# A change to a kernel

A Trainium2 kernel in raw Bass. Each change is traced through the code before it is run; then its result is given, and at the end why.

## The inputs

The reference program's inputs, by name, type and shape:

~~~text
x: float32 [6250, 64]
src: int32 [206250]
dst: int32 [206250]
edge_type_8: int32 [206250]
edge_weight: float32 [206250]
L0_gnn_conv_W: float32 [4, 64, 64]
L0_gnn_conv_b: float32 [4, 64]
L0_gnn_att_W: float32 [4, 1, 128]
L0_gnn_conv_nw: float32 [4, 64]
L0_gnn_conv_nb: float32 [4, 64]
L0_gnn_hid_W: float32 [4, 64, 64]
L0_gnn_hid_b: float32 [4, 64]
L0_gnn_hid_nw: float32 [4, 64]
L0_gnn_hid_nb: float32 [4, 64]
L1_gnn_head_w: float32 [64]
L1_gnn_head_b: float32 [1]
L1_gnn_tail_w: float32 [64]
L1_gnn_tail_b: float32 [1]
L1_gnn_rel_w: float32 [8]
L2_gnn_W1_root: float32 [64, 64]
L2_gnn_W1_rel: float32 [64, 64]
L2_gnn_b1: float32 [64]
L2_gnn_W2_root: float32 [64, 64]
L2_gnn_W2_rel: float32 [64, 64]
L2_gnn_b2: float32 [64]
~~~

## The kernel

This version passes the check below. Parts that the changes do not touch are left out, as marked.

~~~python
from contextlib import ExitStack
import concourse.bass as bass
from concourse import mybir
F32 = mybir.dt.float32
BF16 = mybir.dt.bfloat16
U8 = mybir.dt.uint8
FP8 = mybir.dt.float8e4
I32 = mybir.dt.int32
U16 = mybir.dt.uint16
ALU = mybir.AluOpType
ACT = mybir.ActivationFunctionType
AX = mybir.AxisListType.X
P = 128
# ... lines 14 to 33 left out
HI = H1 * H2
# ... lines 35 to 37 left out
KC = 64
# ... lines 39 to 42 left out
NDB = NRB // 2
UC = 8
GU = KC // UC
HC = 2 * UC
HS = P // HC
# ... lines 48 to 51 left out
BODY = 4
# ... lines 53 to 75 left out
def gnn(nc, x_in, src, dst, etype, eweight, conv_W, conv_b, att_W, conv_nw, conv_nb, hid_W, hid_b, hid_nw, hid_nb,
        head_w, head_b, tail_w, tail_b, rel_w, W1_root, W1_rel, b1, W2_root, W2_rel, b2, out):
    with ExitStack() as ctx:
        def sb(name, shape, dt=F32):
            return ctx.enter_context(nc.sbuf_tensor(name, shape, dt))
        def sem(name):
            return ctx.enter_context(nc.semaphore(name))
# ... lines 83 to 103 left out
        space = sb("space", [P, 41388])
# ... lines 105 to 120 left out
        table = sb("table", [P, 3, HI], BF16)
# ... lines 122 to 154 left out
        byte_of = sb("byte_of", [P, 1])
# ... lines 156 to 191 left out
        w_keep = view(3456, 3 * NRB * KC // 2, BF16).rearrange("p (t k c) -> p t k c", k=3, c=HC)
# ... lines 193 to 195 left out
        cw = space[:, at:at + 5 * P].bitcast(BF16).rearrange("p (h x) -> p h x", h=2); at += 5 * P
        ohlo = space[:, at:at + HC * P].bitcast(BF16).rearrange("p (r s a e) -> p r s a e", r=2, a=P, e=2); at += HC * P
        ohhi = space[:, at:at + HC * NB].bitcast(BF16).rearrange("p (r s a e) -> p r s a e", r=2, a=NB, e=2); at += HC * NB
        ohw = space[:, at:at + 3 * HC * NB].bitcast(BF16).rearrange("p (r k s a e) -> p r k s a e", r=2, k=3, a=NB, e=2); at += 3 * HC * NB
        adj = space[:, at:at + NP // 2].bitcast(U8).rearrange("p (h a s) -> p h a s", h=2, s=P); at += NP // 2
        hi_both = space[:, at:at + HC * NB].bitcast(BF16).rearrange("p (r s a e) -> p r s a e", r=2, a=NB, e=2); at += HC * NB
# ... lines 202 to 233 left out
        keylo = share(6780, KCOL * P // 2, BF16).rearrange("p (k a) -> p k a", a=P)
        keyhi = share(1920, KCOL * NRB // 2, BF16).rearrange("p (k a) -> p k a", a=NRB)
        at = 1920 + KCOL * NRB // 2
        keyf = share(at, KCOL); at += KCOL
        keyi = share(at, 2 * KCOL, I32).rearrange("p (s k) -> p s k", s=2); at += 2 * KCOL
        keyb = share(at, KCOL, BF16).rearrange("p (s k) -> p s k", s=2); at += KCOL
        sum_scan = share(3840, TF)
        upto = share(at, P // 2, BF16); at += P // 2
        every = share(at, P // 2, BF16); at += P // 2
        present = share(at, NRB // 2, BF16); at += NRB // 2
        onesc = share(at, NRB); at += NRB
        run = share(at, 4 * NRB).rearrange("p (s b) -> p s b", s=4); at += 4 * NRB
        assert at <= 3840
        rec8 = recs.bitcast(U8).rearrange("p (b e) -> p b e", e=4 * KC)
        rec_lo, rec_hi = rec8[:, :, 0:KC], rec8[:, :, KC:2 * KC]
        rec_dst = recs.bitcast(U16).rearrange("p (b e) -> p b e", e=2 * KC)[:, :, KC:2 * KC]
        psum = ctx.enter_context(nc.psum_tensor("psum", [P, 8, 512], F32))
        pb = [psum[:, i, :] for i in range(8)]
        tb = [pb[6], pb[7]]
        thirds = [psum[:, i, 0:3 * F].rearrange("p (k f) -> p f k", k=3) for i in range(2)]
        memz = sem("memz"); padz = sem("padz"); padded = sem("padded"); loaded = sem("loaded")
        consts = sem("consts"); identz = sem("identz")
        low_ready = sem("low_ready"); low_psum = sem("low_psum"); low_copied = sem("low_copied")
        low_stored = sem("low_stored")
        rows_ready = sem("rows_ready")
        w_psum = sem("w_psum")
        bb_psum = sem("bb_psum"); bb_copied = sem("bb_copied")
        tile_row = sem("tile_row"); drows = sem("drows"); rp_ready = sem("rp_ready"); rp_psum = sem("rp_psum")
        rp_copied = sem("rp_copied"); rp_stored = sem("rp_stored"); rp_loaded = sem("rp_loaded")
        en_psum = sem("en_psum")
        tile_saved = sem("tile_saved")
        bc_loaded = [sem(f"bc_loaded{h}") for h in range(OR)]
        oh_made = sem("oh_made"); oh_saved = [sem(f"oh_saved{h}") for h in range(OR)]
        xt_init = sem("xt_init"); heads_found = sem("heads_found"); ety_loaded = sem("ety_loaded")
        x_ready = sem("x_ready"); xt_psum = sem("xt_psum"); xt_copied = sem("xt_copied")
        pq_psum = sem("pq_psum"); table_ready = sem("table_ready"); spread_ready = sem("spread_ready")
        heads_done = sem("heads_done"); heads_loaded = sem("heads_loaded"); heads_zero = sem("heads_zero")
        oh_loaded = [sem(f"oh_loaded{h}") for h in range(OR)]
        pick_psum = sem("pick_psum"); pick_read = sem("pick_read")
        last_ready = sem("last_ready"); row_psum = sem("row_psum"); crow_ready = sem("crow_ready")
        col_psum = sem("col_psum")
        logit_ready = sem("logit_ready"); exp_ready = sem("exp_ready")
        scan_ready = sem("scan_ready"); scan_stored = sem("scan_stored"); ends_gathered = [sem(f"ends_gathered{g}") for g in range(len(PARTS))]
        var_ready = sem("var_ready"); std_ready = sem("std_ready")
        mm_psum = sem("mm_psum"); mm_read = sem("mm_read"); part_ready = sem("part_ready"); part_psum = sem("part_psum"); part_read = sem("part_read"); xin_zero = sem("xin_zero")
        x_stored = sem("x_stored")
        rel_w_ready = sem("rel_w_ready"); x_back = sem("x_back")
        square_me = sem("square_me"); squared = sem("squared"); next_ready = sem("next_ready"); next_loaded = sem("next_loaded"); half_ready = sem("half_ready"); counted = sem("counted"); pe_ok = sem("pe_ok"); sp_ok = sem("sp_ok"); digits_ready = sem("digits_ready")
        out_stored = sem("out_stored"); link_done = sem("link_done")
        at_psum = sem("at_psum"); at_read = sem("at_read")
        enc_ready = sem("enc_ready"); enc_stored = sem("enc_stored"); rec_stored = sem("rec_stored")
        keyz = sem("keyz"); key_loaded = sem("key_loaded"); key_onehot = sem("key_onehot"); key_psum = sem("key_psum")
        key_present = sem("key_present"); run_psum = sem("run_psum"); slot_ready = sem("slot_ready"); slot_psum = sem("slot_psum")
        rec_rows = sem("rec_rows"); lo_rows = sem("lo_rows"); hi_rows = sem("hi_rows")
        code_psum = sem("code_psum"); code_read = sem("code_read")
# ... lines 289 to 295 stand in the diff
        adj_stored = [sem("adj_stored0"), sem("adj_stored1")]
        acc_zero = sem("acc_zero"); split_ready = sem("split_ready"); adj_loaded = [sem("adj_loaded0"), sem("adj_loaded1")]
        cast_act = sem("cast_act"); cast_dve = sem("cast_dve"); applied = sem("applied"); row_ready = sem("row_ready")
        place_ready = sem("place_ready"); placed = sem("placed"); merged = sem("merged")
        NXG = -(-NB // 4)
        NMG = -(-NB // 8)
        NLOAD = 28
        ENDS_PER = 16 * HI
        block = ctx.enter_context(nc.Block())
        def node_dram(a):
            n = (NB - 1) * P
            return a[0:n, :].rearrange("(j p) f -> p j f", p=P), a[n:N, :]
        @block.sync
        def _(sp):
            sp.wait_ge(padz, 2)
            for k, (pad, full) in enumerate(pads):
                sp.dma_start(pad[0:E].rearrange("(a b) -> a b", a=125), full.rearrange("(a b) -> a b", a=125)).then_inc(padded, 16)
                fill = padi[0:10, 0:111] if k != 1 else starts[0:10, 0:37]
                if k == 1:
                    for q in range(3):
                        sp.dma_start(pad[E + q * 370:E + q * 370 + 370].rearrange("(a b) -> a b", a=10), fill).then_inc(padded, 16)
                elif k == 3:
                    sp.dma_start(pad[E:EP].rearrange("(a b) -> a b", a=10), fill.bitcast(F32)).then_inc(padded, 16)
                else:
                    sp.dma_start(pad[E:EP].rearrange("(a b) -> a b", a=10), fill).then_inc(padded, 16)
            whole, tail = node_dram(x_in)
            sp.wait_ge(memz, 3)
            sp.dma_start(X[:, 0:NB - 1, :], whole).then_inc(loaded, 16)
            sp.dma_start(X[0:LAST, NB - 1, :], tail).then_inc(loaded, 16)
            for i, a in enumerate([conv_nw, conv_nb, hid_nw, hid_nb]):
                sp.dma_start(norms[:, i, :, :].rearrange("p l f -> p (l f)"),
                             a.rearrange("l f -> (l f)").partition_broadcast(P)).then_inc(loaded, 16)
            sp.dma_start(relw[:, :], rel_w.partition_broadcast(P)).then_inc(loaded, 16)
            with nc.allow_non_contiguous_dma(reason="columns of a few words"):
                for l in range(LAYERS):
                    sp.dma_start(attw[:, l, :], att_W[l, 0, :].rearrange("(h o) -> o h", h=2)).then_inc(loaded, 16)
                sp.dma_start(convw[:, :, 0:F], conv_W.rearrange("l o f -> o l f")).then_inc(loaded, 16)
                sp.dma_start(convw[:, :, F], conv_b.rearrange("l o -> o l")).then_inc(loaded, 16)
                sp.dma_start(hidw[:, :, 0:F], hid_W.rearrange("l o f -> o l f")).then_inc(loaded, 16)
                sp.dma_start(hidw[:, :, F], hid_b.rearrange("l o -> o l")).then_inc(loaded, 16)
                for i, (r, rel, b) in enumerate([(W1_root, W1_rel, b1), (W2_root, W2_rel, b2)]):
                    sp.dma_start(rootw[:, i, :], r).then_inc(loaded, 16)
                    sp.dma_start(biases[:, i, :], b.partition_broadcast(P)).then_inc(loaded, 16)
                    sp.dma_start(relsw[:, i, :], rel).then_inc(loaded, 16)
                for i, (w, b) in enumerate([(head_w, head_b), (tail_w, tail_b)]):
                    sp.dma_start(uv[0:F, LAYERS, i:i + 1], w.unsqueeze(1)).then_inc(loaded, 16)
                    sp.dma_start(uv[F:F + 1, LAYERS, i:i + 1], b.unsqueeze(1)).then_inc(loaded, 16)
                sp.wait_ge(padded, 16 * 10)
                for tile, pad in ((srcFi, src_pad), (dstFi, dst_pad)):
                    sp.dma_start(tile, pad.rearrange("(p t) -> p t", t=TF)).then_inc(loaded, 16)
                sp.dma_start(prevc[1:P, :], dst_pad.rearrange("(p t) -> p t", t=TF)[0:P - 1, TF - 1:TF]).then_inc(loaded, 16)
            with nc.allow_non_contiguous_dma(reason="the first edge of every tile"):
                sp.dma_start(base_i, dst_pad[0:TT * P].rearrange("(t e) -> t e", e=P)[:, 0:1].rearrange("t a -> a t")).then_inc(tile_row, 16)
            sp.wait_ge(keyz, 1)
# ... lines 350 to 407 left out
            for k in range(LAYERS):
# ... lines 409 to 413 left out
                if k == 0:
                    sp.wait_ge(slot_ready, 1)
                    with nc.allow_non_contiguous_dma(reason="columns of halves of blocks"):
                        for table, halves in ((slot_rec, half_rec), (slot_dst, half_dst)):
                            for b in range(2):
                                for w in range(2):
                                    sp.dma_start(halves[KC * b:KC * b + KC, w:NRB:2], table[KC * w:KC * w + KC, b:NRB:2]).then_inc(half_moved, 16)
# ... lines 421 to 447 left out
            def codes_in(n):
                sp.wait_ge(w_stored if n else codes_stored, 16 if n else 64)
                for h in range(2):
                    sp.dma_start(cw[:, h, 0:codes_of[n]], cw_d[n, h, :, 0:codes_of[n]]).then_inc(cw_loaded[h], 16)
            def store_counts(i, h, b, last=False):
                for q, (lo, hi) in enumerate(STORES):
                    sp.wait_ge(adj_made, i * (4 * GU) + ((2 * h + b + 1) * GU + (0 if last else q)))
# ... lines 455 to 458 left out
            def pair(n, i, h, more=True):
                if n == 0:
                    store_counts(i, h, 0)
                if more:
                    sp.wait_ge(hot_ready, i * (2 * HS) + (n * NDB * HS + (h + 1) * HS))
                    sp.sem_inc(sp_ok, 1)
                    at = slice(2 * i + h + 2, 2 * i + h + 3) if isinstance(i, int) else bass.ds(i * 2 + (h + 2), 1)
                    sp.dma_start(cw[:, h, 0:codes_of[n]], cw_d[n, at, :, 0:codes_of[n]].rearrange("d p x -> (d p) x")).then_inc(cw_loaded[h], 16)
# ... lines 467 to 510 left out
        def _(pool):
# ... lines 512 to 544 left out
            def gather_chunks(out, table, each, lo=0, hi=NRB):
                for b in range(lo, hi):
                    nc.gpsimd.indirect_dma_start(out=out[:, b * each:(b + 1) * each], out_offset=None, in_=table,
                                                 in_offset=bass.IndirectOffsetOnAxis(ap=half_rec[:, b:b + 1], axis=0)).then_inc(
                                                     rec_rows if table is rec_d else weight_rows[b // 8], 16)
# ... lines 550 to 587 left out
        def _(act):
# ... lines 589 to 601 left out
                    nc.scalar.copy(xT[0:F, j * P:j * P + n], tb[(turned[0] - 1) % 2][0:F, 0:n]).then_inc(xt_copied, 1)
            copy_xt(0, NB)
            act.wait_ge(half_ready, 1)
            act.wait_ge(bb_copied, 4)
            for j in range(NB):
                if j >= 1:
                    act.wait_ge(counted, j)
                nc.scalar.activation(signs, base_bc, ACT.Sign, bias=gath[:, j:j + 1], scale=-1.0,
                                     accum_out=small[:, 0, j:j + 1]).then_inc(counted, 1)
            act.wait_ge(rp_copied, 1)
            nc.scalar.dma_start(rowptr_d[0:NP].rearrange("(j p) -> j p", p=P), rowbox[0:NB, 0, :]).then_inc(rp_stored, 16)
            nc.scalar.dma_start(rowptr_d[NP:NP + 1].unsqueeze(0), ones_row[0:1, 0:1]).then_inc(rp_stored, 16)
            act.wait_ge(rp_stored, 32)
            nc.scalar.dma_start(rowbox[0:NB, 1, :], rowptr_d[1:NP + 1].rearrange("(j p) -> j p", p=P)).then_inc(rp_loaded, 16)
            nc.scalar.dma_start(rowbox[0:HI, 2, 0:LO], rowptr_d[0:LO * HI].rearrange("(a p) -> a p", p=LO)).then_inc(rp_loaded, 16)
            asked = [0]
            rooted = [0]
            def square(lo, hi):
                asked[0] += 1
                act.wait_ge(square_me, asked[0])
                nc.scalar.activation(SQ[:, lo:hi, :], V[:, lo:hi, :], ACT.Square, scale=DOWN ** 0.5).then_inc(squared, 1)
            def root(lo, hi):
                rooted[0] += 1
                act.wait_ge(var_ready, rooted[0])
                nc.scalar.activation(small[:, 1, lo:hi], small[:, 0, lo:hi], ACT.Sqrt, bias=epsb[:, 0:1],
                                     scale=1.0 / F).then_inc(std_ready, 1)
            def root_all():
                square(0, NB)
                root(0, NB)
            for k in range(LAYERS):
                act.wait_ge(logit_ready, k + 1)
                nc.scalar.activation(peF, peF, ACT.Exp).then_inc(exp_ready, 1)
                if k == 1:
                    act.wait_ge(rec_rows, 16 * NRB)
                    nc.scalar.copy(lo_row.rearrange("p (b e) -> p b e", e=KC), rec_lo).then_inc(lo_rows, 1)
                    for g in range(CODES):
                        n = min(8, NDB - 8 * (g // 2)) * P
                        at = (g // 2) * 8 * P
                        act.wait_ge(code_psum, g + 1)
                        nc.scalar.copy((loT if g % 2 == 0 else hiT)[:, at:at + n], pb[g % 4].bitcast(BF16)[:, 0:n]).then_inc(code_read, 1)
                for g, part in enumerate(PARTS):
                    square(*part)
                    if g:
                        square(*PARTS[g - 1])
                    root(*part)
                    if g:
                        root(*PARTS[g - 1])
                    copy_xt(*part)
                    if g and k < LAYERS - 1:
                        copy_xt(*PARTS[g - 1])
                square(*PARTS[-1])
                root(*PARTS[-1])
                if k < LAYERS - 1:
                    copy_xt(*PARTS[-1])
            root_all()
# ... lines 657 to 662 stand in the diff
                for k in range(2 * GU):
                    b, c = k // GU, (k % GU) * UC
                    if unit:
                        u = i * (4 * GU) + (n * NDB * 2 * GU + h * 2 * GU + k + 1)
                        if n == 0:
                            if k % GU == 0 and not (fixed and i == 0 and h == 0):
                                act.wait_ge(adj_stored[b], i * (32 * len(STORES)) + 16 * len(STORES) * h)
                            act.wait_ge(adj_psum, u)
                            nc.scalar.copy(adj16[:, b, :, c:c + UC],
                                           psum[:, k % 2, 0:UC * NB].rearrange("p (s a) -> p a s", a=NB)).then_inc(adj_made, 1)
                        act.wait_ge(wgt_psum, u)
                        if k == 0 and (n or not fixed or 2 * i + h > 1):
# ... lines 675 to 680 stand in the diff
                    if mix and k == MIXED_OF[n]:
                        if n or not fixed or 2 * i + h > 1:
                            act.wait_ge(slot_rows, D - 1)
                        act.wait_ge(mixed, D)
                        nc.scalar.copy(rowT[:, 1 - h, :], pb[6][:, 0:2 * P]).then_inc(rowt_ready, 1)
            def weighted_sum(n):
                pair(n, 0, 0, mix=False, put=False)
                pair(n, 0, 1, put=False)
                with act.Fori(1, NDB // 2) as i:
                    for h in range(2):
                        pair(n, i, h)
                pair(n, NDB // 2, 0)
                pair(n, NDB // 2, 1, unit=False)
# ... lines 694 to 699 stand in the diff
                if before >= 2 or n:
                    act.wait_ge(applied, q * 4 + (n * NRB + r - 1))
                if load:
                    act.wait_ge(adj_loaded[r % 2], q * 32 + 16 * (n * (NRB // 2) + r // 2 + 1))
                    nc.scalar.copy(adjb[:, r % 2, 0:HALF], adj8[:, r % 2, 0:HALF]).then_inc(cast_act, 1)
            for n in range(2):
                if n == 0:
                    for h in range(2):
                        act.wait_ge(adj_stored[h], 16 * len(STORES) * NDB)
                copy_xt(0, NB)
                for r in range(4):
                    block_step(n, 0, r, r)
                with act.Fori(1, NRB // 4) as q:
                    for r in range(4):
                        block_step(n, q, r, 4)
                for r in range(2):
                    block_step(n, NRB // 4, r, 4)
                if n:
                    root_all()
            weighted_sum(1)
            root_all()
        @block.tensor
        def _(pe):
            pe.wait_ge(identz, 2)
            pe.wait_ge(loaded, 16 * NLOAD)
            for l in range(LAYERS):
                mm = nc.tensor.matmul(pb[4][0:F + 1, 2 * l:2 * l + 2], convw[:, l, :], attw[:, l, :], start=True, stop=True)
            for l in range(LAYERS):
                mm = nc.tensor.transpose(pb[5][0:F + 1, l * F:(l + 1) * F], hidw[:, l, :], ident[0:F, 0:F])
            for l in range(2):
                mm = nc.tensor.transpose(pb[5][0:F, (LAYERS + l) * F:(LAYERS + l + 1) * F], rootw[:, l, :], ident[0:F, 0:F])
            for l in range(2):
                mm = nc.tensor.transpose(pb[4][0:F, 128 + l * F:128 + (l + 1) * F], relsw[:, l, :], ident[0:F, 0:F])
            mm.then_inc(w_psum, 1)
            pe.wait_ge(low_ready, 1)
            for c in range(TF // TC):
                if c >= 2:
                    pe.wait_ge(low_copied, c - 1)
                nc.tensor.transpose(tb[c % 2][0:TC, 0:P], srcF[:, c * TC:(c + 1) * TC], ident[:, :]).then_inc(low_psum, 1)
            pe.wait_ge(low_copied, TF // TC)
            pe.wait_ge(rows_ready, 1)
            for g in range(4):
                nc.tensor.matmul(pb[g][:, 0:TT // 4], ones_row[0:1, :], base_f[:, g * (TT // 4):(g + 1) * (TT // 4)],
                                 start=True, stop=True).then_inc(bb_psum, 1)
            turned = [0]
            def turn(lo, hi):
                for j0 in range(lo, hi, 4):
                    turned[0] += 1
                    if turned[0] > 2:
                        pe.wait_ge(xt_copied, turned[0] - 2)
                    for j in range(j0, min(j0 + 4, hi)):
                        mm = nc.tensor.transpose(tb[(turned[0] - 1) % 2][0:F, (j - j0) * P:(j - j0 + 1) * P], X[:, j, :], ident[:, :])
                    mm.then_inc(xt_psum, 1)
                pe.wait_ge(xt_copied, turned[0])
# ... lines 754 to 793 left out
            def chunk_from(rows, h):
                for b in range(NBK):
                    for t in range(PB):
                        c = (b * PB + t) * P
                        for r in range(3):
                            mm = nc.tensor.matmul(pb[(h % 2) * NBK + b][:, t * HI:(t + 1) * HI], rows[:, h, c:c + P].bitcast(FP8),
                                                  table[:, r, :], start=(r == 0), stop=(r == 2))
# ... lines 801 to 874 left out
                nc.tensor.matmul(pb[5][:, 256:256 + NRB], every, present, start=True, stop=True).then_inc(run_psum, 1)
                pe.wait_ge(slot_ready, 1)
                nc.tensor.matmul(pb[5][:, 384:384 + NRB], ones_row[0:1, :], slot_dst[0:1, :], start=True, stop=True).then_inc(slot_psum, 1)
            def codes():
                pe.wait_ge(lo_rows, 1)
                pe.wait_ge(hi_rows, 1)
                for g in range(CODES):
                    if g >= 4:
                        pe.wait_ge(code_read, g - 3)
                    row = lo_row if g % 2 == 0 else hi_row
                    for q in range(8 * (g // 2), min(8 * (g // 2) + 8, NDB)):
                        mm = nc.tensor.transpose(pb[g % 4].bitcast(BF16)[:, (q % 8) * P:(q % 8 + 1) * P], row[:, q * P:(q + 1) * P], ident_bf[:, :])
                    mm.then_inc(code_psum, 1)
                pe.wait_ge(code_read, CODES)
            def weights():
                for q in range(NWT):
                    pe.wait_ge(weight_rows[q], 16 * (min(8 * q + 8, NRB) - 8 * q))
                    if q >= 4:
                        pe.wait_ge(wt_split, q - 3)
                    for j in range(4 * q, min(4 * q + 4, NDB)):
                        mm = nc.tensor.transpose(pb[q % 4][:, (j - 4 * q) * P:(j - 4 * q + 1) * P], wrow[:, j * P:(j + 1) * P], ident[:, :])
                    mm.then_inc(wt_psum, 1)
                pe.wait_ge(wt_split, NWT)
            pe.wait_ge(bb_copied, 4)
            transpose_x(0)
            pe.wait_ge(xt_init, 2)
            scalars(0)
            for k in range(LAYERS):
                if k == 0:
                    first_pick()
                else:
                    pick(k)
                if k == 0:
                    carries(0)
                carries(2 * k + 1)
                if k == 0:
                    slots()
                if k == 1:
                    codes()
                if k == 2:
                    weights()
                tail_of_layer(k)
            transpose_x(2 * LAYERS)
            scalars(LAYERS)
            pick(LAYERS)
            for n in range(1, 4):
                carries(2 * LAYERS + n, back=int(n == 2))
            def products_of_unit(n, i, h, k, more=None):
                u = i * (4 * GU) + (n * NDB * 2 * GU + h * 2 * GU + k + 1)
                hot = i * (2 * HS) + (n * NDB * HS + h * HS + k // 2 + 1)
                early = k if n + i + h == 0 else 2
                if more is not None:
                    u = more * BODY + u
                    hot = more * (BODY // 2) + hot
# ... lines 929 to 934 stand in the diff
                    if more is not None:
                        pe.sem_inc(pe_ok, 1)
                    for c in range(UC):
                        col = (k % 2) * UC + c
                        mm = nc.tensor.matmul(psum[:, k % 2, c * NB:(c + 1) * NB], ohlo[:, ring, col // 2, :, col % 2],
                                              hi_both[:, ring, col // 2, :, col % 2], start=True, stop=True)
                    mm.then_inc(adj_psum, 1)
                if k % 2 == 0:
                    pe.wait_ge(hot_ready, hot)
                if early >= 2:
                    pe.wait_ge(wgt_made, u - 2)
                if more is not None:
                    pe.sem_inc(pe_ok, 1)
                for c in range(UC):
                    col = (k % 2) * UC + c
                    for r in range(3):
                        for w in range(2):
                            lo, hi = KC * w, KC * w + KC
                            mm = nc.tensor.matmul(psum[:, 2 + 2 * (k % 2) + w, c * NB:(c + 1) * NB], ohlo[lo:hi, ring, col // 2, :, col % 2],
                                                  ohw[lo:hi, ring, r, col // 2, :, col % 2], start=(r == 0), stop=(r == 2))
                mm.then_inc(wgt_psum, 1)
            def spots(n, i, h):
                D = i * 2 + (n * NDB + h)
                pe.wait_ge(slots_copied, D - 1)
                pe.wait_ge(spot_ready, D - 1)
                for b in range(2):
                    there = pb[7][:, (2 + b) * P:(3 + b) * P]
                    mm = nc.tensor.matmul(there[0:F, :], slots2[:, h, b, :], spot[:, h, b, :], start=True, stop=True)
                mm.then_inc(spotted, 1)
            def before_blocks(n, i, h):
                D = i * 2 + (n * NDB + h)
                if n == 0 and 2 <= D + 1 < NDB:
                    pe.wait_ge(pair_step, 5 * (D + 1) + 1)
                pe.wait_ge(wgt_made, i * (4 * GU) + (n * NDB * 2 * GU + h * 2 * GU))
                if n or 2 * i + h > 1:
                    pe.wait_ge(rowt_ready, D - 1)
            def blocks_of_pair(h, lo, hi):
                for a in range(lo, hi):
                    half = F * (a % 2)
                    mm = nc.tensor.matmul(pb[6][half:half + F, 0:2 * P], X[:, a, :], A[:, 1 - h, a, :], start=(a < 2), stop=(a >= NB - 2))
                if hi == NB:
                    mm.then_inc(mixed, 1)
            def rows_of_slots(n, i, h, put):
                D = i * 2 + (n * NDB + h)
                pe.wait_ge(rowt_ready, D)
                if put:
                    pe.wait_ge(summed, D - 1)
                for b in range(2):
                    mm = nc.tensor.matmul(pb[7][:, b * F:(b + 1) * F], rowT[:, 1 - h, b * P:(b + 1) * P], fold[:, :], start=True, stop=True)
                mm.then_inc(slot_rows, 1)
            def looped_pair(n, i, h, unit=True, mix=True, put=True):
                for k in range(FIRST):
                    if unit:
                        products_of_unit(n, i, h, k)
# ... lines 989 to 994 left out
                if unit:
                    with pe.Fori(0, (2 * GU - FIRST) // BODY) as more:
# ... lines 997 to 1002 left out
            def pair(n, i, h, unit=True, mix=True, put=True):
                if n == 0:
                    looped_pair(n, i, h, unit, mix, put)
                    return
                for k in range(2 * GU):
                    if unit:
# ... lines 1009 to 1024 left out
            def weighted_sum(n):
# ... lines 1026 to 1034 left out
                pair(n, NDB // 2, 1, unit=False)
                pair(n, NDB // 2 + 1, 0, unit=False, mix=False)
# ... lines 1037 to 1082 left out
        def _(dve):
# ... lines 1084 to 1096 left out
            nc.vector.tensor_scalar(ident[:, :], iota_row[:, 0:P], iota_col[:, 0:1], None, ALU.is_equal).then_inc(identz, 2)
# ... lines 1098 to 1104 left out
            link(nc.vector.tensor_tensor(cont[:, 1:TF], zF[:, 1:TF], zF[:, 0:TF - 1], ALU.is_equal))
            link(nc.vector.tensor_tensor(cont[:, 0:1], zF[:, 0:1], prevf[:, :], ALU.is_equal))
# ... lines 1107 to 1150 left out
            def table_of(k):
# ... lines 1152 to 1155 left out
                link(nc.vector.tensor_copy(table[:, 0, :], rest[:, 2, :]))
                link(nc.vector.tensor_tensor(rest[:, 0, :], rest[:, 2, :], table[:, 0, :], ALU.subtract))
                link(nc.vector.tensor_copy(table[:, 1, :], rest[:, 0, :]))
                link(nc.vector.tensor_tensor(rest[:, 1, :], rest[:, 0, :], table[:, 1, :], ALU.subtract))
                nc.vector.tensor_copy(table[:, 2, :], rest[:, 1, :]).then_inc(table_ready, 1)
# ... lines 1161 to 1163 left out
            def columns(h):
                nc.vector.tensor_scalar(ohb[:, h, :], bcast[:, h, :], digit[:, 0:1], ONE_FP8, ALU.is_equal,
# ... lines 1166 to 1297 left out
            def weights():
                for q in range(NWT):
# ... lines 1300 to 1305 left out
                    parts = [w_keep[:, cols.start // HC:cols.stop // HC, r, :] for r in range(3)]
                    rest_of = rest_of.rearrange("p (t c) -> p t c", c=HC)
# ... lines 1308 to 1315 left out
            def slots():
# ... lines 1317 to 1334 left out
                link(nc.vector.tensor_tensor(keylo, keyb[:, 0, :].unsqueeze(2).to_broadcast([P, KCOL, P]),
                                             iota_bf[:, :].unsqueeze(1).to_broadcast([P, KCOL, P]), ALU.is_equal))
                nc.vector.tensor_tensor(keyhi, keyb[:, 1, :].unsqueeze(2).to_broadcast([P, KCOL, NRB]),
                                        iota_bf[:, 0:NRB].unsqueeze(1).to_broadcast([P, KCOL, NRB]), ALU.is_equal).then_inc(key_onehot, 1)
# ... lines 1339 to 1351 left out
                link(nc.vector.tensor_scalar(byte_of[:, :], iota_col[:, :], float(KC), None, ALU.is_ge))
                link(nc.vector.tensor_scalar(byte_of[:, :], byte_of[:, :], 255.0, 1.0, ALU.mult, ALU.add))
                dve.wait_ge(slot_ready, 2)
            def relations():
                dve.wait_ge(ety_loaded, 16)
                for e in range(NTYPES):
                    link(nc.vector.tensor_scalar(rel_sum if e == 0 else rel_of, etyI, float(e), relw[:, e:e + 1], ALU.is_equal, ALU.mult))
# ... lines 1359 to 1361 left out
            for k in range(LAYERS):
# ... lines 1363 to 1386 left out
                def convolved(g):
# ... lines 1388 to 1390 left out
                    link(nc.vector.scalar_tensor_tensor(r, n, 0.0, n, ALU.is_equal, ALU.add))
# ... lines 1392 to 1394 left out
                    link(nc.vector.tensor_tensor(v, x, bc(small[:, 5, :], lo, hi), ALU.mult))
                    link(nc.vector.scalar_tensor_tensor(v, v, 0.0, x, ALU.max, ALU.add))
                    link(nc.vector.tensor_scalar(v, v, ROOF, None, ALU.min))
                    ask()
                def hidden(g):
                    lo, hi = PARTS[g]
                    done = k * len(PARTS) + g + 1
                    dve.wait_ge(part_psum, done)
                    p = psum[:, 2 * (g % 2):2 * (g % 2) + 2, :].rearrange("p b x -> p (b x)")[:, 0:(hi - lo) * F].rearrange("p (j f) -> p j f", f=F)
                    nc.vector.scalar_tensor_tensor(V[:, lo:hi, :], p, 0.0, X[:, lo:hi, :], ALU.max, ALU.add).then_inc(part_read, 1)
                    dve.wait_ge(part_read, done)
                    ask()
                for g in range(len(PARTS)):
                    convolved(g)
                    if g:
                        hidden(g - 1)
                    rmsnorm(k, 0, *PARTS[g])
                    if g:
                        rmsnorm(k, 2, *PARTS[g - 1])
                hidden(len(PARTS) - 1)
                rmsnorm(k, 2, *PARTS[-1])
            dve.wait_ge(x_ready, 2 * LAYERS + 1)
            dve.wait_ge(x_back, 32)
            link(nc.vector.tensor_tensor(V[:, :, :], xin, X[:, :, :], ALU.add))
            layernorm()
            pick(LAYERS)
            dve.wait_ge(x_back, 48)
            link(nc.vector.tensor_tensor(peF, peF, zF, ALU.add))
            link(nc.vector.tensor_tensor(peF, peF, relF, ALU.add))
            link(nc.vector.tensor_scalar(reset[:, :], cont[:, :], 1.0, CAP, ALU.subtract, ALU.mult))
            link(scan(2 * LAYERS + 1, zF, peF, reset[:, :], rowc[:, 2, :], ALU.add, ALU.max, -CAP))
            link(nc.vector.tensor_scalar(reset[:, 0:TF - 1], cont[:, 1:TF], 1.0, CAP, ALU.subtract, ALU.mult))
            link(nc.vector.tensor_scalar(reset[:, TF - 1:TF], nextc[:, :], 1.0, CAP, ALU.subtract, ALU.mult))
            link(scan(2 * LAYERS + 2, reset[:, :], peF, reset[:, :], rowc[:, 3, :], ALU.add, ALU.max, -CAP, back=1))
            link(nc.vector.tensor_tensor(zF, zF, reset[:, :], ALU.max))
            link(nc.vector.tensor_tensor(peF, peF, zF, ALU.subtract))
            nc.vector.tensor_scalar(peF, peF, 0.0, None, ALU.min).then_inc(logit_ready, 1)
            dve.wait_ge(exp_ready, LAYERS + 1)
            nc.vector.memset(row_a[:, :], 0.0).then_inc(scan_ready, 1)
            dve.wait_ge(scan_ready, LAYERS + 1)
            link(nc.vector.tensor_scalar(reset[:, :], cont[:, :], CAP, None, ALU.mult))
            scan(2 * LAYERS + 3, zF, peF, reset[:, :], rowc[:, 1, :], ALU.min, ALU.add, 0.0, local=sum_scan).then_inc(scan_ready, 1)
            def twice(n):
                link(nc.vector.tensor_copy(digits, iota_bf[:, :].unsqueeze(2).to_broadcast([P, P, 2])))
                link(nc.vector.memset(acc, 0.0))
            def onehots_of_step(n, i, h, t):
                done = i * (2 * HS) + (n * NDB * HS + h * HS + t)
                ring = t % 2
                def pairs_of(v, wide):
                    return v.rearrange("p (s e) -> p s e", e=2).unsqueeze(2).to_broadcast([P, UC, wide, 2])
                def table(wide):
                    return digits[:, 0:wide, :].unsqueeze(1).to_broadcast([P, UC, wide, 2])
                if t == 0:
                    dve.wait_ge(cw_loaded[h], i * 16 + 16 * (n * (NDB // 2 + 1 - h) + 1))
# ... lines 1449 to 1458 stand in the diff
                each = ohhi[:, ring, :, :, :].unsqueeze(1).to_broadcast([P, 3, UC, NB, 2])
                nc.vector.tensor_tensor(ohw[:, ring, :, :, :, :], each, three, ALU.mult).then_inc(hot_ready, 1)
            def weights_of_pair(i, h, at):
                first = i * 10 + at
                dve.wait_ge(pair_psum, max(2, i * 2 + (at // 5 + 1)) if isinstance(i, int) else i * 2 + (at // 5 + 1))
                rest_of = w_left[:, h, 0:P]
                nc.vector.tensor_copy(rest_of, pb[6][:, (2 + h) * P:(3 + h) * P]).then_inc(pair_step, 1)
                dve.wait_ge(pair_step, first + 1)
                rest_of = rest_of.rearrange("p (t c) -> p t c", c=HC)
                parts = [cw[:, h, 2 * P:5 * P].rearrange("p (t k c) -> p t k c", k=3, c=HC)[:, :, r, :] for r in range(3)]
                nc.vector.tensor_copy(parts[0], rest_of).then_inc(pair_step, 1)
                dve.wait_ge(pair_step, first + 2)
                nc.vector.tensor_tensor(rest_of, rest_of, parts[0], ALU.subtract).then_inc(pair_step, 1)
                dve.wait_ge(pair_step, first + 3)
                nc.vector.tensor_copy(parts[1], rest_of).then_inc(pair_step, 1)
                dve.wait_ge(pair_step, first + 4)
                nc.vector.tensor_tensor(parts[2], rest_of, parts[1], ALU.subtract).then_inc(pair_step, 1)
            def pair(n, i, h, bases, unit=True, mix=True, put=True, more=True):
                D = i * 2 + (n * NDB + h)
                for t in range(HS):
                    if unit:
                        onehots_of_step(n, i, h, t)
                    if n == 0 and more and t == 0 and mix:
                        weights_of_pair(i, 1 - h, 5 * h + 5)
                    if put and t == 2:
                        dve.wait_ge(spotted, D - 1)
                        for b in range(2):
                            win = acc[0:F, bass.ds(bases[2 * h + b], P)]
                            ins = nc.vector.tensor_tensor(win, pb[7][0:F, (2 + b) * P:(3 + b) * P], win, ALU.add)
                            if b == 0:
                                ins.then_inc(half_summed, 1)
                                dve.wait_ge(half_summed, D - 1)
                            else:
                                ins.then_inc(summed, 1)
                    if mix and t == 5:
                        for b in range(2):
                            block = bass.ds(i * 4 + (2 * h - 2 + b), 1) if not isinstance(i, int) else slice(4 * i + 2 * h - 2 + b, 4 * i + 2 * h - 1 + b)
                            ins = nc.vector.tensor_scalar(spot[:, 1 - h, b, :], iota_row[:, :], slot_rel[:, block], None, ALU.is_equal)
                        ins.then_inc(spot_ready, 1)
            def bases_of(i, count=4):
                return nc.values_load_multi_w_load_instructions(slot_base[0:1, bass.ds(i * 4 - 4, count)], engines=[mybir.EngineType.DVE],
                                                                min_val=0, max_val=N - 1)[1]
            def weighted_sum(n):
                twice(n)
                if n == 0:
                    for h in range(2):
                        weights_of_pair(0, h, 5 * h)
                pair(n, 0, 0, None, mix=False, put=False)
                pair(n, 0, 1, None, put=False)
                with dve.Fori(1, NDB // 2) as i:
                    bases = bases_of(i)
                    for h in range(2):
                        pair(n, i, h, bases)
                bases = bases_of(NDB // 2)
                pair(n, NDB // 2, 0, bases, more=False)
                pair(n, NDB // 2, 1, bases, unit=False, more=False)
                bases = bases_of(NDB // 2 + 1, 2)
                pair(n, NDB // 2 + 1, 0, bases, unit=False, mix=False)
                dve.wait_ge(summed, (n + 1) * NDB)
            weighted_sum(0)
            def from_acc(n, scale):
                if scale:
# ... lines 1521 to 1523 left out
                for g in range(NB // 7):
# ... lines 1525 to 1527 left out
                    if scale:
# ... lines 1529 to 1532 left out
                if scale:
# ... lines 1534 to 1536 left out
            def block_step(n, q, r, before, load=True, row=True):
# ... lines 1538 to 1546 left out
                if load:
                    if before >= 4 or n:
                        dve.wait_ge(placed, q * 4 + (n * NRB + r - 3))
                    nc.vector.tensor_scalar(place[:, r, :], iota_row[:, :], slot_near[:, bass.ds(q * 4 + r, 1)], None,
                                            ALU.is_equal).then_inc(place_ready, 1)
# ... lines 1552 to 1618 left out
~~~

## The check

Each version is built for the chip and then run in the instruction-level simulator with its race detector on. The run must end, and the outputs must be finite and agree with the reference within bounds. A version can fail by a data race, a semaphore race, a deadlock, NaN or inf, wrong values, a read of memory that it has not written, or a refusal by the build. The simulator fills memory that was never written with NaN and refuses most reads of bytes that still belong to an earlier tile. The race detector takes semaphore waits and drains, with what follows from them, as order. Queue order serves between TensorE's matmuls and transposes, except in the row-tile case below; on another engine it does not order a compute instruction's write after an earlier compute instruction's read, whatever the distance. It also counts as data races, when nothing orders them, two engines on one PSUM bank and 32-partition quadrant, reads included; two matmuls from different row tiles of one tiling mode into one bank and quadrant; and two Pool instructions in which different Q7 cores both read or both write the same 16 partitions, the cores being counted from each operand's start partition. A wait on an engine's compute instruction covers its earlier compute instructions. Most reads of SBUF or PSUM bytes last written under another tensor's name are refused, padding included.

## Change 1, to the kernel above

~~~diff
--- before.py
+++ after.py
@@ -289,7 +289,7 @@
         half_moved = sem("half_moved"); weight_rows = [sem(f"weight_rows{q}") for q in range(NWT)]; wt_psum = sem("wt_psum"); wt_split = sem("wt_split")
         pair_rows = [sem("pair_rows0"), sem("pair_rows1")]; pair_psum = sem("pair_psum"); pair_step = sem("pair_step"); sums_stored = sem("sums_stored"); sums_gathered = sem("sums_gathered")
         w_kept = sem("w_kept"); codes_stored = sem("codes_stored"); w_stored = sem("w_stored"); cw_loaded = [sem("cw_loaded0"), sem("cw_loaded1")]
-        hi_made = sem("hi_made"); codes_ready = sem("codes_ready"); hot_ready = sem("hot_ready")
+        hi_made = sem("hi_made"); codes_ready = sem("codes_ready"); lo_made = sem("lo_made"); hot_ready = sem("hot_ready")
         adj_psum = sem("adj_psum"); adj_made = sem("adj_made"); wgt_psum = sem("wgt_psum"); wgt_made = sem("wgt_made")
         mixed = sem("mixed"); rowt_ready = sem("rowt_ready"); slot_rows = sem("slot_rows"); slots_copied = sem("slots_copied")
         spot_ready = sem("spot_ready"); spotted = sem("spotted"); summed = sem("summed"); half_summed = sem("half_summed")
@@ -657,6 +657,10 @@
             copy_xt(0, NB)
             act.wait_ge(logit_ready, LAYERS + 1)
             nc.scalar.activation(peF, peF, ACT.Exp).then_inc(exp_ready, 1)
+            def scaled_codes(i, h, t):
+                act.wait_ge(hi_made, i * (2 * HS) + (h * HS + t + 1))
+                nc.scalar.activation(hi_both[:, t % 2, :, :, :], ohhi[:, t % 2, :, :, :], ACT.Identity,
+                                     scale=byte_of[:, 0:1]).then_inc(codes_ready, 1)
             def pair(n, i, h, unit=True, mix=True, put=True):
                 D = i * 2 + (n * NDB + h)
                 fixed = isinstance(i, int)
@@ -675,6 +679,8 @@
                             act.wait_ge(mixed, D - 1)
                         nc.scalar.copy(A[:, h, :, b * P:(b + 1) * P].rearrange("p a (w s) -> p w a s", w=2)[:, :, :, c:c + UC],
                                        psum[:, 2 + 2 * (k % 2):4 + 2 * (k % 2), 0:UC * NB].rearrange("p w (s a) -> p w a s", a=NB)).then_inc(wgt_made, 1)
+                    if unit and n == 0 and k % 2 == 0 and (k + 2 < 2 * GU or not fixed or 2 * i + h + 1 < NDB):
+                        scaled_codes(i, h, k // 2 + 1)
                     if put and k == 0:
                         act.wait_ge(slot_rows, D - 1)
                         nc.scalar.copy(slots2[:, h, :, 0:F], pb[7][:, 0:P].rearrange("p (b x) -> p b x", b=2)).then_inc(slots_copied, 1)
@@ -694,6 +700,7 @@
                 pair(n, NDB // 2 + 1, 0, unit=False, mix=False)
             act.wait_ge(scan_stored, 16 * (LAYERS + 1))
             act.wait_ge(sums_stored, 16)
+            scaled_codes(0, 0, 0)
             weighted_sum(0)
             root_all()
             def block_step(n, q, r, before, load=True):
@@ -929,6 +936,7 @@
                 ring = (k // 2) % 2
                 if n == 0:
                     if k % 2 == 0:
+                        pe.wait_ge(lo_made, hot)
                         pe.wait_ge(codes_ready, hot)
                     if early >= 2:
                         pe.wait_ge(adj_made, u - 2)
@@ -1449,10 +1457,10 @@
                 if not (isinstance(i, int) and n + i + h == 0 and t < 2):
                     dve.wait_ge(wgt_psum, i * (4 * GU) + 2 * (n * NDB * HS + h * HS + t - 1))
                 nc.vector.tensor_tensor(ohhi[:, ring, :, :, :], pairs_of(cw[:, h, P + t * HC:P + (t + 1) * HC], NB), table(NB), ALU.is_equal).then_inc(hi_made, 1)
-                nc.vector.tensor_tensor(ohlo[:, ring, :, :, :], pairs_of(cw[:, h, t * HC:(t + 1) * HC], P), table(P), ALU.is_equal)
+                low = nc.vector.tensor_tensor(ohlo[:, ring, :, :, :], pairs_of(cw[:, h, t * HC:(t + 1) * HC], P), table(P), ALU.is_equal)
+                if n == 0:
+                    low.then_inc(lo_made, 1)
                 dve.wait_ge(hi_made, done + 1)
-                if n == 0:
-                    nc.vector.tensor_scalar(hi_both[:, ring, :, :, :], ohhi[:, ring, :, :, :], byte_of[:, 0:1], None, ALU.mult).then_inc(codes_ready, 1)
                 if n == 0 and t == 0:
                     dve.wait_ge(pair_step, i * 10 + 5 * (h + 1))
                 three = cw[:, h, 2 * P + t * 3 * HC:2 * P + (t + 1) * 3 * HC].rearrange("p (k s e) -> p k s e", k=3, e=2).unsqueeze(3).to_broadcast([P, 3, UC, NB, 2])
~~~

### Trace

1. The diff in order.
- Semaphore list: adds `lo_made`.
- ACT: adds `scaled_codes(i, h, t)`. It waits `hi_made`, reads `ohhi[:, t % 2]` and `byte_of`, writes `hi_both[:, t % 2]` and increments `codes_ready`.
- ACT `pair`: calls it at even k when n == 0, for step `k // 2 + 1`, before the `slots2` copy.
- ACT before `weighted_sum(0)`: calls `scaled_codes(0, 0, 0)`.
- PE `products_of_unit`: adds `pe.wait_ge(lo_made, hot)`.
- DVE `onehots_of_step`: the `ohlo` instruction increments `lo_made` when n == 0; the DVE multiply into `hi_both` is removed.

2. Counts. KC = 64 and UC = 8 give GU = 8, HC = 16, HS = 8, so a pair has 16 units and 8 steps. Does ACT produce exactly the steps that PE waits for? The call before the loop gives step 0, waiting `hi_made` 1. In pair 0, k = 0, 2, ..., 12 give steps 1 to 7, and k = 14 calls t = 8, which waits `hi_made` 9. That is step 0 of pair 1, and t % 2 = 0 is its ring. In the dynamic loop `not fixed` is true, so k = 14 always makes the next pair's step 0: at i = 5, h = 1, t = 8 it waits 80 + 8 + 9 = 97, where DVE's step 0 of pair 11 lands with done + 1 = 96 + 1. For the last unit pair, `pair(n, NDB // 2, 0)`, the fixed test `2 * i + h + 1 < NDB` with odd NDB (the pair structure needs it odd) is NDB < NDB, false, so k = 14 makes nothing. The total is 8·NDB, and PE's last wait is `hot` = 8·NDB. The counts agree.

3. Semaphore order. `hi_made` and `lo_made` are incremented by DVE alone, `codes_ready` by ACT alone after the removal. `lo_made` rises once per step at n == 0 and PE waits it at `hot` = done + 1. During n = 1 `hi_made` goes on rising, but ACT calls `scaled_codes` only at n == 0. No wait can be met by a different engine's increment.

4. Operand legality and values. The ACTIVATE reads a bf16 SBUF view [P, 8, NB, 2], takes a [P, 1] fp32 `scale`, and writes a bf16 view of the same shape. The Trainium skill's ScalarE page gives func(scale * in + bias) with scale as an immediate or a per-partition pointer. `byte_of` is (0 or 1) · 255 + 1, so 1 or 256. Times a one-hot 0 or 1, it is exact in bf16. `Identity` is one of the cheap functions that the skill calls filler in every table set.

5. Are `byte_of` and `ohhi` visible to ACT? `byte_of` is written on DVE in `slots()`, long before `hi_made`. A wait on a DVE compute instruction covers earlier DVE compute ones, and the awaited instruction is itself the writer of `ohhi`. Both reads are ordered by `act.wait_ge(hi_made, ...)`. The first write of `hi_both` also inherits through it what DVE had waited for about the older tenants of `space`.

6. Can ACT overwrite `hi_both` while PE still reads that ring? Step 5 of pair 0 uses ring 1, last read at step 3. Before its `ohhi`, DVE waits `wgt_psum` at 2·(5 − 1) = 8, so units 0 to 7, steps 0 to 3, are finished. PE's adjacency matmuls of a unit precede its weight matmuls in order. ACT's wait for `hi_made` 6 carries this over. At t = 8 the DVE wait is 2·7 = 14 units, steps 0 to 6; ring 0 was last read at step 6. Closed by the `wgt_psum` line.

7. Can DVE overwrite `ohhi` while ACT still reads it? Step 2 rewrites ring 0 after `wgt_psum` ≥ 2, which PE reaches only past `pe.wait_ge(codes_ready, 1)` for step 0. That wait covers ACT's read. At the first step of n = 1, done = 8·NDB and the wait is 2·(8·NDB − 1): that covers step 8·NDB − 2, the same ring, and so ACT's read of it. The read of step 8·NDB − 1 is covered by the next step's wait.

8. Does removing the DVE multiply lose an order? `codes_ready` used to imply that `ohlo` was finished, being later on DVE. `lo_made` now gives that, with all DVE work before it. For n = 1 PE reads `ohlo` only after `hot_ready`, issued after it. `dve.wait_ge(hi_made, done + 1)` still precedes the `ohw` multiply.

9. Does the new ACT wait close a cycle? After unit 2t ACT waits for DVE's step t + 1, which needs weight products of steps up to t − 1 only. PE needs `adj_made` of unit u − 2, so it can have run those. At k = 14 the next pair's step 0 needs `cw_loaded`, issued by SP after `hot_ready` of the pair before the current one; ACT has passed that pair. At `MIXED_OF`, ACT has already made the codes of every unit up to k + 2, as far as `adj_made` lets PE go. The startup call needs nothing from ACT's later work in the printed lines.

10. A sharper case is k = 0 with `put`. ACT now waits for DVE's step 1 before the `slots2` copy. DVE's step 1 follows `weights_of_pair` at t = 0, which waits `pair_psum`. PE's `spots` waits `slots_copied`. If PE issued `spots` before the transposes raising `pair_psum`, a ring would form. PE's call places (lines 989 to 994) are left out. What prints bounds them: PE's unit 2 already needed DVE's step 1, so those transposes stand before unit 2; `spotted` is needed by DVE only before step 3, unit 6. No printed line puts `spots` ahead of the transposes. DVE's own `spotted` wait is at t == 2, after step 1, so it does not feed the ring.

11. Bank use: the new ACTIVATE touches SBUF only, so no PSUM bank gains an access. Forecast: the riskiest new access is ACT's read of `ohhi` against its rewrite two steps later, closed by `codes_ready` into PE and `wgt_psum` back to DVE. The remaining doubt is the unprinted place of `spots`, which could only bring a hang. The counts, orders and values followed here point to a pass.

Verdict before the run: it passes the check (chance of passing: 80 in 100).

### Result

The version passed the check. It also gave the right result on a Trainium2 chip.

## Why change 1 passed

A near version failed with a data race:

~~~text
RaceCondition: Single-core race (core 0)
READ(space) without proper synchronization with prior op WRITE(space) which is DVE instruction #1294, but this READ is only synchronized with DVE instructions through #1293.
Prior Instruction I-78290 : DVE TensorTensor out=[dt.bfloat16@space_set+64256:[[82776, 128], [1, 2048]]] in=[dt.bfloat16@space_set+62976:[[82776, 128], [2, 8], [0, 128], [1, 2]], dt.bfloat16@V_set+3080:[[6272, 128], [0, 8], [1, 256]]] op=AluOpType.is_equal 
[cut]
~~~

From that version to this one:

~~~diff
--- before.py
+++ after.py
@@ -290,5 +290,5 @@
         pair_rows = [sem("pair_rows0"), sem("pair_rows1")]; pair_psum = sem("pair_psum"); pair_step = sem("pair_step"); sums_stored = sem("sums_stored"); sums_gathered = sem("sums_gathered")
         w_kept = sem("w_kept"); codes_stored = sem("codes_stored"); w_stored = sem("w_stored"); cw_loaded = [sem("cw_loaded0"), sem("cw_loaded1")]
-        hi_made = sem("hi_made"); codes_ready = sem("codes_ready"); hot_ready = sem("hot_ready")
+        hi_made = sem("hi_made"); codes_ready = sem("codes_ready"); lo_made = sem("lo_made"); hot_ready = sem("hot_ready")
         adj_psum = sem("adj_psum"); adj_made = sem("adj_made"); wgt_psum = sem("wgt_psum"); wgt_made = sem("wgt_made")
         mixed = sem("mixed"); rowt_ready = sem("rowt_ready"); slot_rows = sem("slot_rows"); slots_copied = sem("slots_copied")
@@ -937,4 +937,5 @@
                 if n == 0:
                     if k % 2 == 0:
+                        pe.wait_ge(lo_made, hot)
                         pe.wait_ge(codes_ready, hot)
                     if early >= 2:
@@ -1457,5 +1458,7 @@
                     dve.wait_ge(wgt_psum, i * (4 * GU) + 2 * (n * NDB * HS + h * HS + t - 1))
                 nc.vector.tensor_tensor(ohhi[:, ring, :, :, :], pairs_of(cw[:, h, P + t * HC:P + (t + 1) * HC], NB), table(NB), ALU.is_equal).then_inc(hi_made, 1)
-                nc.vector.tensor_tensor(ohlo[:, ring, :, :, :], pairs_of(cw[:, h, t * HC:(t + 1) * HC], P), table(P), ALU.is_equal)
+                low = nc.vector.tensor_tensor(ohlo[:, ring, :, :, :], pairs_of(cw[:, h, t * HC:(t + 1) * HC], P), table(P), ALU.is_equal)
+                if n == 0:
+                    low.then_inc(lo_made, 1)
                 dve.wait_ge(hi_made, done + 1)
                 if n == 0 and t == 0:
~~~

The place most easily broken is PE's read of `ohlo`. In the kernel before the change, DVE made `ohlo`, then multiplied into `hi_both` with `.then_inc(codes_ready, 1)`, so `pe.wait_ge(codes_ready, hot)` also covered the earlier `ohlo` write: by the check's text, a wait on an engine's compute instruction covers its earlier compute instructions.

Now ACT raises `codes_ready` after waiting only for `hi_made`, which sits on the `ohhi` instruction, one before `ohlo`. That chain reaches DVE only through `ohhi`. The passing version puts `lo_made` on the `ohlo` instruction, and `pe.wait_ge(lo_made, hot)` stands before the adjacency matmuls.

The near version lacks exactly these lines. Its message names a DVE `is_equal` write to `space` with an output of 2048 elements per partition and a first input walked as [8, 128, 2]: `ohlo`'s shape for one ring. The read is ordered through #1293 only, against writer #1294. The reader is cut from the message; it is likely PE's matmul on `ohlo`.

The reuse directions also hold: DVE's `wgt_psum` wait before rewriting a ring covers PE's reads of `ohlo` and `hi_both`, and PE's `codes_ready` wait carries ACT's read of `ohhi` into that count.

The trace in hindsight. Step 8 decided it: `codes_ready` no longer implies `ohlo`, and `lo_made` restores that. The recounts hold: 8 steps a pair, `hi_made` 97 at i = 5, h = 1, t = 8, and `wgt_psum` 8 and 14. Step 2 misnames one pair: counted from 0, i = 5, h = 1 is itself pair 11, and the step that lands with 96 + 1 is step 0 of pair 12.

Step 9 holds: at n = 0, for pair 2i + h, SP waits `hot_ready` at `i * (2 * HS) + (h + 1) * HS`, which is that pair's own last step, then loads `cw` two pairs on; the load for the next pair thus follows `hot_ready` of the pair before the current one, as the step says.

Step 10 rested on left-out PE lines for the place of `spots`; the pass settles that no hang arises in the simulator, and the stated chip run also gave the right result.

To carry over. When an instruction that carries a semaphore increment moves to another engine, check every write the old increment covered by being later on its queue, and find the wait that now covers each for the consumer.
